# A change to a kernel

A Trainium2 kernel in raw Bass. Each change is traced through the code before it is run; then its result is given, and at the end why.

## The inputs

The reference program's inputs, by name, type and shape:

~~~text
x: float32 [4, 512, 512]
ctx_1024: float32 [4, 512, 256]
L0_attn_weight_qkv: float32 [768, 512]
L0_attn_weight_proj: float32 [512, 512]
L0_xattn_in_proj_w: float32 [512, 256]
L0_xattn_conv_w: float32 [512, 4]
L0_xattn_conv_b: float32 [512]
L0_xattn_x_proj_w: float32 [48, 512]
L0_xattn_dt_proj_w: float32 [512, 16]
L0_xattn_dt_proj_b: float32 [512]
L0_xattn_A_log: float32 [512, 16]
L0_xattn_D: float32 [512]
L0_ffn_lut: float32 [16]
L0_ffn_gate_idx: int32 [1376, 512]
L0_ffn_up_idx: int32 [1376, 512]
L0_ffn_down_idx: int32 [512, 1376]
~~~

## The kernel

This version passes the check below. Parts that the changes do not touch are left out, as marked.

~~~python
import concourse.bass as bass
from concourse import mybir
from contextlib import ExitStack
S, L, H = 4, 512, 512
QT, HD = 4, 32
DM, DI, DS, DR, TAPS = 256, 512, 16, 16, 4
P = 128
LQ = L // S
ET = DI // P
HT = H // P
CR = 4
DR_RING = 6
ST_RING = 6
F = 1376
FT = -(-F // P)
FLAST = F - (FT - 1) * P
EPS = 1e-5
MASKED = -1e30
def decoder_kernel(nc, xT, x, ctxT, wqkvT, wpT, ipT, chan, xpT, dtT, lut, idx, ident_c, headsum_c, spread_c,
                   pick_c, out):
    f32, bf16, i32 = mybir.dt.float32, mybir.dt.bfloat16, mybir.dt.int32
    ALU, ACT, AX = mybir.AluOpType, mybir.ActivationFunctionType, mybir.AxisListType
    x1_scratch = nc.dram_tensor("x1_scratch", [S, L, H], f32, kind="Internal").ap()
    y_scratch = nc.dram_tensor("y_scratch", [S, DI, L], f32, kind="Internal").ap()
    c_scratch = nc.dram_tensor("c_scratch", [S, DS, L], f32, kind="Internal").ap()
    x2_scratch = nc.dram_tensor("x2_scratch", [S, L, H], f32, kind="Internal").ap()
    wd_scratch = nc.dram_tensor("wd_scratch", [FT, P, H], f32, kind="Internal").ap()
    top = ExitStack()
    with top:
        def sem(name, ctx=top):
            return ctx.enter_context(nc.semaphore(name))
        ident = top.enter_context(nc.sbuf_tensor("ident", [P, P], f32))
        banks = top.enter_context(nc.psum_tensor("banks", [P, 8, 512], f32))
        stats = top.enter_context(nc.sbuf_tensor("stats", [P, 4, 6], f32))
        meanvar = top.enter_context(nc.sbuf_tensor("meanvar", [P, 4, 2], f32))
        vareps = top.enter_context(nc.sbuf_tensor("vareps", [P, 4], f32))
        rstd = top.enter_context(nc.sbuf_tensor("rstd", [P, 4], f32))
        shift = top.enter_context(nc.sbuf_tensor("shift", [P, 4], f32))
        minus_half = top.enter_context(nc.sbuf_tensor("minus_half", [P, 4], f32))
        stage1(nc, top, ident, banks, (stats, meanvar, vareps, rstd, shift, minus_half), xT, x, ctxT, wqkvT, wpT,
               ipT, chan, xpT, dtT, ident_c, x1_scratch, y_scratch, c_scratch)
        stage234(nc, top, ident, banks, (stats, meanvar, vareps, rstd, shift, minus_half), lut, idx,
                 x1_scratch, y_scratch, x2_scratch, wd_scratch, out)
def stage1(nc, top, ident, banks, ln, xT, x, ctxT, wqkvT, wpT, ipT, chan, xpT, dtT, ident_c, x1_scratch,
           y_scratch, c_scratch):
    f32 = mybir.dt.float32
    ALU, ACT, AX = mybir.AluOpType, mybir.ActivationFunctionType, mybir.AxisListType
    stats, meanvar, vareps, rstd, shift, minus_half = ln
    ctx = ExitStack()
    with ctx:
        def sb(name, shape, dt=f32):
            return ctx.enter_context(nc.sbuf_tensor(name, shape, dt))
        def sem(name):
            return ctx.enter_context(nc.semaphore(name))
        NH = 4 * QT
        wqkv = sb("wqkv", [P, HT, 6 * P])
        wp = sb("wp", [P, QT, H])
        ip = sb("ip", [P, DM // P, DI])
        ch = sb("ch", [P, ET, TAPS + 3 + DS])
        xp_w = sb("xp_w", [P, ET, 3 * DS])
        dt_w = sb("dt_w", [DR, DI])
        negA = sb("negA", [P, ET, DS])
        ctx_sb = sb("ctx_sb", [P, DM // P, L])
        xT_sb = sb("xT_sb", [P, HT, S, LQ])
        x_sb = sb("x_sb", [P, S, H])
        q = sb("q", [P, S, H])
        kv = sb("kv", [P, S, 2 * P])
        prod_a = sb("prod_a", [P, 4, H])
        prod_b = sb("prod_b", [P, 3, H])
        score = sb("score", [P, S, S, NH])
        prob = sb("prob", [P, S, S, NH])
        rowmax = sb("rowmax", [P, S, NH])
        rowsum = sb("rowsum", [P, S, NH])
        rowinv = sb("rowinv", [P, S, NH])
        attT = sb("attT", [P, S, QT, LQ])
        conv_in = sb("conv_in", [P, ET, TAPS - 1 + L])
        conv_acc = sb("conv_acc", [P, ET, L])
        expneg = sb("expneg", [P, ET, L])
        u = sb("u", [P, 2, ET, L])
        delta = sb("delta", [P, 2, ET, L])
        bc_rows = sb("bc_rows", [2 * DS, L])
        dt_lo = sb("dt_lo", [DR, L])
        BT = sb("BT", [P, 2, S, DS])
        duT = sb("duT", [P, S, DI])
        scaled = sb("scaled", [P, 2, S, DI])
        crep = sb("crep", [P, CR, L])
        decay = sb("decay", [P, DR_RING, L])
        state = sb("state", [P, ST_RING, L])
        relu = conv_in[:, :, TAPS - 1:]
        du = expneg
        conv_w = lambda et, j: ch[:, et, j:j + 1]
        conv_b = lambda et: ch[:, et, TAPS:TAPS + 1]
        dt_b = lambda et: ch[:, et, TAPS + 1:TAPS + 2]
        skip_d = lambda et: ch[:, et, TAPS + 2:TAPS + 3]
        a_log = ch[:, :, TAPS + 3:TAPS + 3 + DS]
        (ip_in, ch_in, wqkv_in, w_in, ctx_in, xT_in, x_in, negA_ready, setup_done, half_ready, inproj_out, xp_ready,
         conv_tap, u_ready, xproj_out, bc_ready, bt_out, bt_ready, delta_out, abs_ready, expneg_ready, relu_ready,
         onep_ready, ln_ready, corr_ready, base_ready, delta_ready, du_ready, duT_out, duT_ready, scaled_ready,
         decay_ready, dbu_out, scan_ready, hc_ready, nsum_done, y_ready, kv_out, kv_ready, q_out, q_ready, prod_ready,
         score_ready, max_ready, sub_ready, exp_ready, sum_ready, inv_ready, prob_ready, pv_step, att_out, attT_ready,
         proj_out, res_ready, stat_ready, mv_ready, ve_ready, rstd_ready, shift_ready, x1_ready, c_stored, x1_out,
         y_out) = [sem(n) for n in (
             "ip_in ch_in wqkv_in w_in ctx_in xT_in x_in negA_ready setup_done half_ready inproj_out xp_ready "
             "conv_tap u_ready xproj_out bc_ready bt_out bt_ready delta_out abs_ready expneg_ready relu_ready "
             "onep_ready ln_ready corr_ready base_ready delta_ready du_ready duT_out duT_ready scaled_ready "
             "decay_ready dbu_out scan_ready hc_ready nsum_done y_ready kv_out kv_ready q_out q_ready prod_ready "
             "score_ready max_ready sub_ready exp_ready sum_ready inv_ready prob_ready pv_step att_out attT_ready "
             "proj_out res_ready stat_ready mv_ready ve_ready rstd_ready shift_ready x1_ready c_stored x1_out "
             "y_out").split()]
        crep_in = [sem(f"crep_in{r}") for r in range(CR)]
        UN = DS * ET
        UNITS = S * UN
        LAG = 4
        N_W = 4
        DOWN = (3, 2, 1, 0)
        nth = lambda s: S - 1 - s
        PV = ([(3, j) for j in range(4)] + [(3, "half"), (3, "sum")] + [(2, j) for j in range(3)]
              + [(2, "half"), (2, "sum")] + [(1, 0), (1, 1), (1, "sum"), (0, 0)])
        PV_DONE = {3: PV.index((3, "sum")) + 1, 2: PV.index((2, "sum")) + 1, 1: PV.index((1, "sum")) + 1,
                   0: len(PV)}
        N_PV = len(PV)
        CONV = [(0, 0), (0, 1), (1, 0), (1, 1), (0, 2), (2, 0), (0, 3), (2, 1), (1, 2), (3, 0), (1, 3), (3, 1), (2, 2),
                (2, 3), (3, 2), (3, 3)]
        conv_count = lambda j, et: CONV.index((j, et)) + 1
        RAMP_JOBS = ([("in", 0, et) for et in range(ET)] + [("kv", 0, s) for s in range(S)] + [("q", 0, 3)]
                     + [("xp", 0, 0), ("bt", 0, 0)] + [("dt", 0, et) for et in range(ET)]
                     + [("q", 0, 2), ("q", 0, 1), ("q", 0, 0)] + [("duT", 0, lc) for lc in range(S)])
        EARLY_ATT = {(2, 0): 3, (2, 2): 2, (3, 0): 1, (3, 2): 0}
        JOBS_AT = {(0, 1): ("in", 0), (0, 3): ("in", 1), (1, 1): ("in", 2), (1, 3): ("in", 3),
# ... lines 130 to 133 left out
                   (10, 1): ("proj", 3), (11, 1): ("proj", 2), (12, 1): ("proj", 1), (13, 1): ("proj", 0),
                   (13, 3): ("duT", 0), (14, 0): ("duT", 1), (14, 1): ("duT", 2), (14, 2): ("duT", 3),
                   (15, 0): ("att", 3), (15, 1): ("att", 2), (15, 2): ("att", 1), (15, 3): ("att", 0)}
        def jobs_of(b, n, et):
            out = []
            if b == 0 and (n, et) in EARLY_ATT:
                out.append(("att", 0, EARLY_ATT[n, et]))
            if (n, et) in JOBS_AT:
                kind, i = JOBS_AT[n, et]
                if kind == "proj":
                    out.append((kind, b, i))
                elif b + 1 < S:
                    out.append((kind, b + 1, i))
            return out
        ORDERED = RAMP_JOBS + [job for b in range(S) for n in range(DS) for et in range(ET) for job in jobs_of(b, n, et)]
        bank_of = lambda job: 2 + ORDERED.index(job) % 2
        with nc.Block() as block:
            @block.sync
            def _(sp):
                def load_ctx(m):
                    if m:
                        sp.wait_ge(inproj_out, ET * m)
                    sp.dma_start(ctx_sb[:], ctxT.rearrange("(t p) (b l) -> p t b l", p=P, b=S)[:, :, m, :])\
                        .then_inc(ctx_in, 16)
                def load_xT(c):
                    if c:
                        sp.wait_ge(q_out, S * c)
                        sp.wait_ge(kv_out, S * c)
                    for t in range(HT):
                        source = xT.rearrange("(t p) (s c l) -> t p s c l", p=P, s=S, c=S)[t, :, :, c, :]
                        sp.dma_start(xT_sb[:, t], source).then_inc(xT_in, 16)
                def load_x(c):
                    if c:
                        sp.wait_ge(x1_out, 16 * c)
                    sp.dma_start(x_sb[:], x.rearrange("s (c p) h -> p s c h", p=P)[:, :, c, :]).then_inc(x_in, 16)
                def store_c(m):
                    sp.wait_ge(bc_ready, 2 * m + 1)
                    sp.dma_start(c_scratch[m], bc_rows[DS:2 * DS, :]).then_inc(c_stored, 16)
                def repeat_c(g):
                    m, n = divmod(g, DS)
                    if n == 0:
                        sp.wait_ge(c_stored, 16 * (m + 1))
                    if g >= CR:
                        sp.wait_ge(hc_ready, ET * (g - CR) + ET)
                    sp.dma_start(crep[:, g % CR, :], c_scratch[m, n:n + 1, :].to_broadcast([P, L]))\
                        .then_inc(crep_in[g % CR], 16)
                def store_x1(c):
                    sp.wait_ge(x1_ready, S * c + S)
                    sp.dma_start(x1_scratch.rearrange("s (c p) h -> p s c h", p=P)[:, :, c, :], x_sb[:])\
                        .then_inc(x1_out, 16)
                def store_y(m):
                    sp.wait_ge(y_ready, ET * m + ET)
                    sp.dma_start(y_scratch.rearrange("b (t p) l -> p b t l", p=P)[:, m], u[:, m % 2])\
                        .then_inc(y_out, 16)
# ... lines 188 to 195 left out
                for b in range(S):
                    for n in range(DS):
                        g = DS * b + n + CR - 1
                        if n == 0:
                            if b == 0:
                                load_xT(1)
                            else:
                                store_x1(b - 1)
                        if n == 1 and b:
                            load_x(b)
                            store_y(b - 1)
                        if n == 3 and b + 2 < S:
                            load_ctx(b + 2)
                        if n == 6 and b + 1 < S:
                            store_c(b + 1)
                        if n == 11 and b + 2 < S:
                            load_xT(b + 2)
                        if g < DS * S:
# ... lines 214 to 217 left out
                sp.wait_ge(y_out, 16 * S)
            @block.tensor
            def _(pe):
                mm = nc.tensor.matmul
                def wait_for_bank(job):
                    at = ORDERED.index(job)
# ... lines 224 to 236 left out
                    elif kind == "dt":
                        pe.wait_ge(relu_ready, ET * m + i + 1)
                    elif kind == "duT":
                        pe.wait_ge(duT_ready, S * m + i + 1)
                    elif kind == "att":
                        pe.wait_ge(attT_ready, S * m + nth(i) + 1)
                    else:
                        pe.wait_ge(res_ready, S * m + nth(i) + 1)
                def in_proj(m, et, bank):
                    if et == 0:
                        pe.wait_ge(ctx_in, 16 * m + 16)
                    for t in range(DM // P):
                        last = mm(banks[:, bank, :], ip[:, t, et * P:(et + 1) * P], ctx_sb[:, t, :],
                                  start=t == 0, stop=t == DM // P - 1)
                    last.then_inc(inproj_out, 1)
                def project_kv(c, s, bank):
                    if s == 0:
                        pe.wait_ge(xT_in, 64 * c + 64)
                        pe.wait_ge(wqkv_in, 16)
                    for t in range(HT):
                        last = mm(banks[:, bank, 0:2 * P], xT_sb[:, t, s, :], wqkv[:, t, QT * P:6 * P],
                                  start=t == 0, stop=t == HT - 1)
                    last.then_inc(kv_out, 1)
                def project_q(c, s, bank):
                    for t in range(HT):
                        last = mm(banks[:, bank, :], xT_sb[:, t, s, :], wqkv[:, t, 0:QT * P],
                                  start=t == 0, stop=t == HT - 1)
                    last.then_inc(q_out, 1)
                def x_proj(m, bank):
                    pe.wait_ge(w_in, 16 * N_W)
                    pe.wait_ge(u_ready, ET * m + ET)
                    for et in range(ET):
                        last = mm(banks[0:3 * DS, bank, :], xp_w[:, et, :], u[:, m % 2, et, :],
                                  start=et == 0, stop=et == ET - 1)
                    last.then_inc(xproj_out, 1)
                def b_transposed(m, bank):
                    pe.wait_ge(bc_ready, 2 * m + 1)
                    for lc in range(S):
                        last = nc.tensor.transpose(banks[:, bank, lc * DS:(lc + 1) * DS],
                                                   bc_rows[0:DS, lc * LQ:(lc + 1) * LQ], ident[0:DS, 0:DS])
                    last.then_inc(bt_out, 1)
                def delta_mm(m, et, bank):
                    pe.wait_ge(bc_ready, 2 * m + 2)
                    mm(banks[:, bank, :], dt_w[:, et * P:(et + 1) * P], dt_lo[:], start=True, stop=True)\
                        .then_inc(delta_out, 1)
                def du_transposed(m, lc, bank):
                    pe.wait_ge(du_ready, ET * m + ET)
                    for et in range(ET):
                        last = nc.tensor.transpose(banks[:, bank, et * P:(et + 1) * P],
                                                   du[:, et, lc * LQ:(lc + 1) * LQ], ident[:])
                    last.then_inc(duT_out, 1)
                def attention_transposed(c, s, bank):
                    pe.wait_ge(pv_step, N_PV * c + PV_DONE[s])
                    for t in range(QT):
                        last = nc.tensor.transpose(banks[:, bank, t * LQ:(t + 1) * LQ], q[:, s, t * P:(t + 1) * P],
                                                   ident[:])
                    last.then_inc(att_out, 1)
                def project(c, s, bank):
                    pe.wait_ge(attT_ready, S * c + nth(s) + 1)
                    for t in range(QT):
                        last = mm(banks[:, bank, :], attT[:, s, t, :], wp[:, t, :], start=t == 0, stop=t == QT - 1)
                    last.then_inc(proj_out, 1)
                def do_job(job):
                    kind, m, i = job
                    wait_for_bank(job)
                    bank = bank_of(job)
                    if kind == "in":
                        in_proj(m, i, bank)
                    elif kind == "kv":
                        project_kv(m, i, bank)
                    elif kind == "q":
                        project_q(m, i, bank)
                    elif kind == "xp":
                        x_proj(m, bank)
                    elif kind == "bt":
                        b_transposed(m, bank)
                    elif kind == "dt":
                        delta_mm(m, i, bank)
                    elif kind == "duT":
                        du_transposed(m, i, bank)
                    elif kind == "att":
                        attention_transposed(m, i, bank)
                    else:
                        project(m, i, bank)
                def input_transposed(k):
                    g, et = divmod(k, ET)
                    if et == 0:
                        pe.wait_ge(scaled_ready, S * g + S)
                    if k >= 2:
                        pe.wait_ge(scan_ready, k - 1)
                    for lc in range(S):
                        last = nc.tensor.transpose(banks[:, k % 2, lc * LQ:(lc + 1) * LQ],
                                                   scaled[:, g % 2, lc, et * P:(et + 1) * P], ident[:])
                    last.then_inc(dbu_out, 1)
                def add_to_sum(k):
                    b, n, et = k // UN, k // ET % DS, k % ET
                    if n == 0 and b:
                        pe.wait_ge(y_ready, ET * (b - 1) + et + 1)
                    pe.wait_ge(hc_ready, k + 1)
                    mm(banks[:, 4 + et, :], ident[:], state[:, k % ST_RING, :], start=n == 0, stop=n == DS - 1)\
                        .then_inc(nsum_done, 1)
                pe.wait_ge(ip_in, 16)
                for job in RAMP_JOBS:
                    do_job(job)
                for k in range(UNITS):
                    input_transposed(k)
                    for job in jobs_of(k // UN, k // ET % DS, k % ET):
                        do_job(job)
                    if k >= LAG:
                        add_to_sum(k - LAG)
                for k in range(UNITS - LAG, UNITS):
                    add_to_sum(k)
            @block.scalar
            def _(act):
                A = nc.scalar.activation
                act.dma_start(ch[:], chan).then_inc(ch_in, 16)
                act.dma_start(wqkv[:], wqkvT.rearrange("(t p) n -> p t n", p=P)).then_inc(wqkv_in, 16)
                act.dma_start(xp_w[:], xpT.rearrange("(t p) n -> p t n", p=P)).then_inc(w_in, 16)
                act.dma_start(dt_w[:], dtT).then_inc(w_in, 16)
                act.dma_start(ident[:], ident_c).then_inc(w_in, 16)
                act.dma_start(wp[:], wpT.rearrange("(t p) n -> p t n", p=P)).then_inc(w_in, 16)
                act.wait_ge(ch_in, 16)
                A(negA[:], a_log, ACT.Exp).then_inc(negA_ready, 1)
                def keep_in(m, et):
                    if et == 0 and m:
                        act.wait_ge(delta_ready, ET * m)
                    act.wait_ge(inproj_out, ET * m + et + 1)
                    A(conv_in[:, et, TAPS - 1:], banks[:, bank_of(("in", m, et)), :], ACT.Copy).then_inc(xp_ready, 1)
                def keep_kv(c, s):
                    if s == 0 and c:
                        act.wait_ge(pv_step, N_PV * c)
                    act.wait_ge(kv_out, S * c + s + 1)
                    A(kv[:, s, :], banks[:, bank_of(("kv", c, s)), 0:2 * P], ACT.Copy).then_inc(kv_ready, 1)
                def keep_q(c, s):
                    if s == S - 1 and c:
                        act.wait_ge(att_out, S * c)
                    act.wait_ge(q_out, S * c + nth(s) + 1)
                    A(q[:, s, :], banks[:, bank_of(("q", c, s)), :], ACT.Copy).then_inc(q_ready, 1)
                def silu_u(m):
                    if m >= 2:
                        act.wait_ge(y_out, 16 * (m - 1))
                    for et in range(ET):
                        act.wait_ge(conv_tap, 16 * m + conv_count(TAPS - 1, et))
                        A(u[:, m % 2, et, :], conv_acc[:, et, :], ACT.Silu).then_inc(u_ready, 1)
                def keep_bc(m):
                    bank = bank_of(("xp", m, 0))
                    if m:
                        act.wait_ge(c_stored, 16 * m)
                        act.wait_ge(bt_out, m)
                    act.wait_ge(xproj_out, m + 1)
                    A(bc_rows[:], banks[0:2 * DS, bank, :], ACT.Copy).then_inc(bc_ready, 1)
                    A(dt_lo[:], banks[2 * DS:3 * DS, bank, :], ACT.Copy).then_inc(bc_ready, 1)
                def keep_bt(m):
                    act.wait_ge(bt_out, m + 1)
                    A(BT[:, m % 2].rearrange("p c n -> p (c n)"), banks[:, bank_of(("bt", m, 0)), 0:S * DS], ACT.Copy)\
                        .then_inc(bt_ready, 1)
                def absolute(m, et):
                    if et == 0 and m:
                        act.wait_ge(duT_out, S * m)
                    act.wait_ge(delta_out, ET * m + et + 1)
                    A(expneg[:, et, :], banks[:, bank_of(("dt", m, et)), :], ACT.Abs, bias=dt_b(et))\
                        .then_inc(abs_ready, 1)
                def exp_negative(m):
                    act.wait_ge(abs_ready, ET * m + ET)
                    A(expneg[:], expneg[:], ACT.Exp, scale=-1.0).then_inc(expneg_ready, 1)
                def log_onep(m):
                    act.wait_ge(onep_ready, m + 1)
                    A(delta[:, m % 2], conv_acc[:], ACT.Ln).then_inc(ln_ready, 1)
                def keep_duT(m, lc):
                    if lc == 0 and m:
                        act.wait_ge(scaled_ready, S * DS * m)
                    act.wait_ge(duT_out, S * m + lc + 1)
                    A(duT[:, lc, :], banks[:, bank_of(("duT", m, lc)), :], ACT.Copy).then_inc(duT_ready, 1)
                def exp_scores(c):
                    act.wait_ge(sub_ready, c + 1)
                    A(prob[:], prob[:], ACT.Exp, scale=float(HD) ** -0.5).then_inc(exp_ready, 1)
                def keep_attT(c, s):
                    if s == S - 1 and c:
                        act.wait_ge(proj_out, S * c)
                    act.wait_ge(att_out, S * c + nth(s) + 1)
                    A(attT[:, s].rearrange("p t l -> p (t l)"), banks[:, bank_of(("att", c, s)), :], ACT.Copy)\
                        .then_inc(attT_ready, 1)
                def scale_input(g):
                    m, n = divmod(g, DS)
                    if n == 0:
                        act.wait_ge(duT_ready, S * m + S)
                        act.wait_ge(bt_ready, m + 1)
                    if g >= 2:
                        act.wait_ge(dbu_out, ET * (g - 2) + ET)
                    for lc in range(S):
                        A(scaled[:, g % 2, lc, :], duT[:, lc, :], ACT.Copy, scale=BT[:, m % 2, lc, n:n + 1])\
                            .then_inc(scaled_ready, 1)
                def decays(g):
                    m, n = divmod(g, DS)
                    for et in range(ET):
                        k = ET * g + et
                        if n == 0:
                            act.wait_ge(delta_ready, ET * m + et + 1)
                        if k >= DR_RING:
                            act.wait_ge(scan_ready, k - DR_RING + 1)
                        A(decay[:, k % DR_RING, :], delta[:, m % 2, et, :], ACT.Exp, scale=negA[:, et, n:n + 1])\
                            .then_inc(decay_ready, 1)
                for et in range(ET):
                    keep_in(0, et)
                keep_kv(0, 0)
                keep_kv(0, 1)
                silu_u(0)
                keep_kv(0, 2)
                keep_kv(0, 3)
                keep_q(0, 3)
                keep_bc(0)
                keep_bt(0)
                for et in range(ET):
                    absolute(0, et)
                exp_negative(0)
                keep_q(0, 2)
                keep_q(0, 1)
                log_onep(0)
                keep_q(0, 0)
                act.wait_ge(setup_done, 3)
                for et in range(S):
# ... lines 458 to 461 left out
                for b in range(S):
                    more = b + 1 < S
                    m = c = b + 1
                    for n in range(DS):
                        if more:
# ... lines 467 to 485 left out
                            elif n == 8:
                                log_onep(m)
                        if b and n == 0:
                            for s in DOWN[1:]:
                                keep_attT(b, s)
                        g = DS * b + n + 1
                        if g < DS * S and n < DS - 1:
                            scale_input(g)
                        if more:
                            if n == 6:
                                absolute(m, 0)
                            elif n == 14:
                                keep_duT(m, 0)
                                keep_duT(m, 1)
                        if g < DS * S and n < DS - 1:
                            decays(g)
                        if more:
# ... lines 503 to 536 left out
            def _(dve):
                V = nc.vector
                def conv(m, i):
                    j, et = CONV[i]
                    tap = conv_in[:, et, j:j + L]
                    if j == 0:
                        if et == 0 and m:
                            dve.wait_ge(ln_ready, m)
                        dve.wait_ge(xp_ready, ET * m + et + 1)
# ... lines 546 to 551 left out
                def positive(m, et):
                    dve.wait_ge(abs_ready, ET * m + et + 1)
                    V.tensor_scalar(relu[:, et, :], banks[:, bank_of(("dt", m, et)), :], dt_b(et), 0.0, ALU.add,
                                    ALU.max).then_inc(relu_ready, 1)
                def one_plus(m):
                    dve.wait_ge(expneg_ready, m + 1)
                    V.tensor_scalar(conv_acc[:], expneg[:], 1.0, None, ALU.add).then_inc(onep_ready, 1)
                def correction(m):
                    dve.wait_ge(onep_ready, m + 1)
                    V.scalar_tensor_tensor(expneg[:], conv_acc[:], -1.0, expneg[:], ALU.add, ALU.subtract)\
                        .then_inc(corr_ready, 1)
                def softplus_base(m):
                    dve.wait_ge(corr_ready, m + 1)
                    dve.wait_ge(relu_ready, ET * m + ET)
                    V.tensor_tensor(relu, relu, expneg[:], ALU.subtract).then_inc(base_ready, 1)
                def softplus(m, et):
                    dve.wait_ge(base_ready, m + 1)
                    dve.wait_ge(ln_ready, m + 1)
                    V.tensor_tensor(delta[:, m % 2, et, :], delta[:, m % 2, et, :], relu[:, et, :], ALU.add)\
                        .then_inc(delta_ready, 1)
                def delta_u(m, et):
                    dve.wait_ge(delta_ready, ET * m + et + 1)
                    V.tensor_tensor(du[:, et, :], delta[:, m % 2, et, :], u[:, m % 2, et, :], ALU.mult)\
                        .then_inc(du_ready, 1)
                def head_sums(c, i):
                    buf = prod_a if i in (3, 1) else prod_b
                    dve.wait_ge(prod_ready, S * c + nth(i) + 1)
                    V.tensor_reduce(score[:, i, 0:i + 1, :], buf[:, 0:i + 1, :].rearrange("p j (h d) -> p j h d", d=HD),
                                    AX.X, ALU.add).then_inc(score_ready, 1)
                def softmax_difference(c):
                    dve.wait_ge(score_ready, S * c + S)
                    V.tensor_reduce(rowmax[:], score[:].rearrange("p i j h -> p i h j"), AX.X, ALU.max)\
                        .then_inc(max_ready, 1)
                    dve.wait_ge(max_ready, c + 1)
                    V.tensor_tensor(prob[:], score[:], rowmax[:].unsqueeze(2).to_broadcast([P, S, S, NH]),
                                    ALU.subtract).then_inc(sub_ready, 1)
                def softmax_quotient(c):
                    dve.wait_ge(exp_ready, c + 1)
                    V.tensor_reduce(rowsum[:], prob[:].rearrange("p i j h -> p i h j"), AX.X, ALU.add)\
                        .then_inc(sum_ready, 1)
                    dve.wait_ge(sum_ready, c + 1)
                    V.reciprocal(rowinv[:], rowsum[:]).then_inc(inv_ready, 1)
                    dve.wait_ge(inv_ready, c + 1)
                    V.tensor_tensor(prob[:], prob[:], rowinv[:].unsqueeze(2).to_broadcast([P, S, S, NH]), ALU.mult)\
                        .then_inc(prob_ready, 1)
                def residual(c, s):
                    dve.wait_ge(proj_out, S * c + nth(s) + 1)
                    if s == S - 1:
                        dve.wait_ge(x_in, 16 * c + 16)
                    V.tensor_tensor(x_sb[:, s, :], banks[:, bank_of(("proj", c, s)), :], x_sb[:, s, :], ALU.add)\
                        .then_inc(res_ready, 1)
                    dve.wait_ge(res_ready, S * c + nth(s) + 1)
                    V.bn_stats(stats[:, s, :], x_sb[:, s, :]).then_inc(stat_ready, 1)
                    dve.wait_ge(stat_ready, S * c + nth(s) + 1)
                    V.bn_aggr(meanvar[:, s, :], stats[:, s, :]).then_inc(mv_ready, 1)
                def variance(c):
                    dve.wait_ge(mv_ready, S * c + S)
                    V.tensor_scalar(vareps[:], meanvar[:, :, 1], EPS, None, ALU.add).then_inc(ve_ready, 1)
                def mean_shift(c):
                    dve.wait_ge(rstd_ready, c + 1)
                    V.scalar_tensor_tensor(shift[:], meanvar[:, :, 0], -1.0, rstd[:], ALU.mult, ALU.mult)\
                        .then_inc(shift_ready, 1)
                def normalized(c, s):
                    dve.wait_ge(shift_ready, c + 1)
                    V.tensor_scalar(x_sb[:, s, :], x_sb[:, s, :], rstd[:, s:s + 1], shift[:, s:s + 1],
                                    ALU.mult, ALU.add).then_inc(x1_ready, 1)
                def scan(k):
                    dve.wait_ge(dbu_out, k + 1)
                    dve.wait_ge(decay_ready, k + 1)
                    if k >= ST_RING:
                        dve.wait_ge(nsum_done, k - ST_RING + 1)
                    V.tensor_tensor_scan(state[:, k % ST_RING, :], decay[:, k % DR_RING, :], banks[:, k % 2, :], 0.0,
                                         ALU.mult, ALU.add).then_inc(scan_ready, 1)
                def skip_add(b, et):
                    dve.wait_ge(nsum_done, UN * b + UN - ET + et + 1)
                    V.scalar_tensor_tensor(u[:, b % 2, et, :], u[:, b % 2, et, :], skip_d(et), banks[:, 4 + et, :],
                                           ALU.mult, ALU.add).then_inc(y_ready, 1)
# ... lines 629 to 650 left out
                for b in range(S):
                    more = b + 1 < S
                    m = c = b + 1
                    for n in range(DS):
                        for et in range(ET):
                            at = (n, et)
                            scan(UN * b + ET * n + et)
                            if b == 0 and at == (0, 0):
                                softmax_quotient(0)
                            if b:
# ... lines 661 to 730 left out
            def _(pool):
                G = nc.gpsimd
                def head_products(c, i):
                    buf = prod_a if i in (3, 1) else prod_b
                    if i == S - 1:
                        pool.wait_ge(kv_ready, S * c + S)
                    if i < 2:
                        pool.wait_ge(score_ready, S * c + nth(i + 2) + 1)
                    pool.wait_ge(q_ready, S * c + nth(i) + 1)
                    shape = [P, i + 1, QT, P]
                    G.tensor_tensor(buf[:, 0:i + 1, :].rearrange("p j (t d) -> p j t d", d=P),
                                    q[:, i, :].rearrange("p (t d) -> p t d", d=P).unsqueeze(1).to_broadcast(shape),
                                    kv[:, 0:i + 1, 0:P].unsqueeze(2).to_broadcast(shape), ALU.mult)\
                        .then_inc(prod_ready, 1)
                def weighted_values(c, at):
# ... lines 746 to 749 left out
                    if what in ("half", "sum"):
                        pool.wait_ge(pv_step, N_PV * c + at)
                    if i == 3 and what == "half":
                        G.tensor_tensor(buf[:, 0:2, :], buf[:, 0:2, :], buf[:, 2:4, :], ALU.add).then_inc(pv_step, 1)
                    elif what == "half":
# ... lines 755 to 768 left out
                def output_product(k):
                    g, et = divmod(k, ET)
                    if et == 0:
                        pool.wait_ge(crep_in[g % CR], 16 * (g // CR) + 16)
                    pool.wait_ge(scan_ready, k + 1)
                    G.tensor_tensor(state[:, k % ST_RING, :], state[:, k % ST_RING, :], crep[:, g % CR, :], ALU.mult)\
                        .then_inc(hc_ready, 1)
                def inverse_root(c):
                    pool.wait_ge(ve_ready, c + 1)
                    if c:
                        pool.wait_ge(x1_ready, S * c)
                    G.tensor_tensor(rstd[:], vareps[:], minus_half[:], ALU.pow).then_inc(rstd_ready, 1)
# ... lines 781 to 784 left out
                for b in range(S):
                    more = b + 1 < S
                    c = b + 1
                    for n in range(DS):
                        for et in range(ET):
                            at = (n, et)
                            output_product(UN * b + ET * n + et)
                            if b == 0 and 1 <= ET * n + et:
                                for at_pv in range(2 * (ET * n + et) - 2, min(2 * (ET * n + et), N_PV)):
                                    weighted_values(0, at_pv)
# ... lines 795 to 807 left out
def stage234(nc, top, ident, banks, ln, lut, idx, x1_scratch, y_scratch, x2_scratch, wd_scratch, out):
    f32, f32r, i32 = mybir.dt.float32, mybir.dt.float32r, mybir.dt.int32
    ALU, ACT, AX = mybir.AluOpType, mybir.ActivationFunctionType, mybir.AxisListType
    stats, meanvar, vareps, rstd, shift, minus_half = ln
    ctx = ExitStack()
    with ctx:
        def sb(name, shape, dt=f32):
            return ctx.enter_context(nc.sbuf_tensor(name, shape, dt))
        def sem(name):
            return ctx.enter_context(nc.semaphore(name))
# ... lines 818 to 835 left out
        WD, HG, HTILE = FT * H, 512, FT * P
# ... lines 837 to 860 left out
        TT = S * L // P
        GT = 4
        TB = S * L // 512
        RR = 4
        LEAF_ROLE = [0, 1, 2, 3, 1, 3, 2, 4]
        MUX = [(0, 1, 1), (2, 3, 1), (0, 2, 2), (1, 3, 1), (2, 4, 1), (1, 2, 2), (0, 1, 3)]
        MUX_LEAVES = [2, 4, 4, 6, 7, 7, 7]
        MUX_AFTER = {2: 2, 5: 5, 6: 6}
        LEAF_AFTER = {4: 1, 5: 2, 6: 3}
        LEAF_AFTER_LAST = {1: 5, 2: 4, 3: 6}
        ROLES = [(None, 0, 1, 3, 2), (None, 2, 3, 1, 0)]
        def buffer(role, c, parity):
            return leaf[:, ROLES[parity][role], :] if role else w32[:, c, :]
        def X2T_BANK(b, ht):
            return (6 + ht) % 8 if b < 3 else 6 + ht % 2
        ORDER = [("split", 4), ("split", 5), ("norm", 0), ("norm", 1), ("split", 6), ("norm", 2), ("norm", 3),
# ... lines 877 to 880 left out
        with nc.Block() as block:
            @block.sync
            def _(sp):
                def load_idx(f, c):
                    sp.dma_start(idx_sb[:, c, :], idx[f, :, c * H:(c + 1) * H]).then_inc(idx_in[c], 16)
                def next_idx(f, c):
                    sp.wait_ge(mux_ready, f * 21 + 7 * c + 7)
                    load_idx(f + 1, c)
                def store_x2(b):
                    sp.wait_ge(x2_ready, b * 4 + 4)
                    sp.dma_start(x2_scratch[b].rearrange("(t p) h -> p t h", p=P), x1b[b]).then_inc(x2_out, 16)
                def store_wd(f):
                    sp.wait_ge(mux_ready, f * 21 + 21)
                    sp.dma_start(wd_scratch[f], w32[:, 2, :]).then_inc(wd_stored, 16)
# ... lines 895 to 932 left out
                sp.wait_ge(stored, TT * 16)
            @block.tensor
            def _(pe):
                mm = nc.tensor.matmul
                def residual(b):
                    pe.wait_ge(x1_in[b], 16)
                    for lt in range(4):
                        if b:
                            pe.wait_ge(x2_ready, (b - 1) * 4 + lt + 1)
                        mm(banks[:, 2 + lt, :], ident[:], x1b[b][:, lt, :], start=True, stop=False)
                        if lt == 0:
                            pe.wait_ge(gated, b + 1)
                        for et in range(4):
                            last = mm(banks[:, 2 + lt, et * P:(et + 1) * P], yb[b][:, et, lt * P:(lt + 1) * P],
                                      ident[:], start=False, stop=et == 3)
                        last.then_inc(sum_out, 1)
                def x2_over(b):
                    pe.wait_ge(x2_ready, b * 4 + 4)
                    for ht in range(4):
                        if b:
                            pe.wait_ge(x2lo_ready, b * 4 + ht - (1 if b == 3 and ht >= 2 else 3))
                        for lt in range(4):
                            last = nc.tensor.transpose(banks[:, X2T_BANK(b, ht), lt * P:(lt + 1) * P],
                                                       x1b[b][:, lt, ht * P:(ht + 1) * P], ident[:])
                        last.then_inc(x2T_out, 1)
# ... lines 958 to 985 left out
                def down(bank, f, hi, lo):
                    rows = P if f < FT - 1 else FLAST
                    for n, (h, w) in enumerate(((hi, wd[0]), (hi, wd[1]), (lo, wd[0]))):
                        last = mm(banks[:, bank, :], h[0:rows], w[0:rows, f, :],
                                  start=f == 0 and n == 0, stop=f == FT - 1 and n == 2)
                    return last
# ... lines 992 to 1001 left out
                def four_tiles(t0, first=False):
                    for d in range(4):
                        pe.wait_ge(hlo_ready, t0 + d - GT + 1)
                        if not first:
                            pe.wait_ge(res_ready, t0 + d - 3)
                        for f in range(FT):
                            last = down(4 + d, f, h_hi[d % 2][:, f, :], h_lo[d % 2][:, f, :])
                        last.then_inc(down_out, 1)
# ... lines 1010 to 1013 left out
            def _(act):
                A = nc.scalar.activation
                def gates(b):
                    act.wait_ge(x1_in[b], 16)
                    if b >= 2:
                        act.wait_ge(gated, b - 1)
                    A(gate[b % 2], x1b[b], ACT.Silu).then_inc(gate_ready, 1)
                def norm_apply(b):
                    act.wait_ge(shift_ready, b + 1)
                    for lt in range(4):
                        A(x1b[b][:, lt, :], banks[:, 2 + lt, :], ACT.Identity, bias=shift[:, lt:lt + 1],
                          scale=rstd[:, lt:lt + 1]).then_inc(x2_ready, 1)
                def x2T_hi(b):
                    for ht in range(HT):
                        act.wait_ge(x2T_out, b * 4 + ht + 1)
                        A(x2T[:, 0, ht, b * 512:(b + 1) * 512], banks[:, X2T_BANK(b, ht), :], ACT.Copy)\
                            .then_inc(x2hi_ready, 1)
                def leaves(f, c, par, js=range(7), first=False):
# ... lines 1032 to 1034 left out
                    for j in js:
# ... lines 1036 to 1045 left out
                        A(buffer(LEAF_ROLE[j], c, parity), bit0[:, parity, :], ACT.Identity,
                          bias=table[:, 2 * j:2 * j + 1], scale=table_gap[:, j:j + 1]).then_inc(leaf_ready, 1)
                        if j == 3 and c:
                            act.wait_ge(mux_ready, n7)
                            if not first and not isinstance(f, int) or isinstance(f, int) and f >= 2:
                                act.wait_ge(gate_up_out, f * 4 - 4)
                            A(wgu[:, par, c - 1, 0, :], w32[:, c - 1, :], ACT.Copy).then_inc(whi_ready, 1)
                def silus(f, tb):
                    act.wait_ge(gate_up_out, f * 4 + tb + 1)
                    if not isinstance(f, int) or f or tb >= 2:
                        act.wait_ge(h_ready, f * 4 + tb - 1)
                    A(silu[:, tb % 2, :], banks[:, 2 * tb, :], ACT.Silu).then_inc(silu_ready, 1)
# ... lines 1058 to 1074 left out
                def tile(f, par):
                    for c in range(3):
                        leaves(f + 1, c, par)
                        silus(f, c)
                    silus(f, 3)
# ... lines 1080 to 1087 left out
                for f in range(FT):
                    act.wait_ge(wd_in[f % 3], 16 * (f // 3 + 1))
                    A(wd[0][:, f, :], w32[:, f % 3, :], ACT.Copy).then_inc(wdhi_ready, 1)
                    if f >= 2:
                        act.wait_ge(group_step, f - 1)
                    A(hg[f % 2][0], hT[:, f, 0:GT * P], ACT.Copy).then_inc(hghi_ready, 1)
                for what, t in ORDER:
                    if what == "split":
                        if t >= GT + 2:
                            act.wait_ge(down_out, t - 1)
                        A(h_hi[t % 2], hT[:, :, t * P:(t + 1) * P], ACT.Copy).then_inc(hhi_ready, 1)
                    else:
                        act.wait_ge(shift4_ready, t + 1)
                        A(res[:, t % RR, :], res[:, t % RR, :], ACT.Identity, bias=shift[:, t % 4:t % 4 + 1],
                          scale=rstd[:, t % 4:t % 4 + 1]).then_inc(out_ready, 1)
            @block.vector
            def _(dve):
                V = nc.vector
                def take_bit(k, f, c, parity):
                    if k == 0:
                        dve.wait_ge(idx_in[c], f * 16 + 16)
                    else:
                        if not (isinstance(f, int) and f == 0 and c == 0):
                            dve.wait_ge(mux_ready, f * 21 + 7 * c - 7 + 4 + k)
                    dst = bits[:, k - 1, :] if k else bit0[:, parity, :]
                    V.tensor_scalar(dst, idx_sb[:, c, :], 1 << k, None, ALU.bitwise_and).then_inc(bits_ready, 1)
# ... lines 1114 to 1131 left out
                def norm_factors(b):
                    for lt in range(4):
                        dve.wait_ge(sum_out, b * 4 + lt + 1)
                        V.bn_stats(stats[:, lt, :], banks[:, 2 + lt, :]).then_inc(stat_ready, 1)
                    for lt in range(4):
                        dve.wait_ge(stat_ready, b * 4 + lt + 1)
                        V.bn_aggr(meanvar[:, lt, :], stats[:, lt, :]).then_inc(mv_ready, 1)
                    dve.wait_ge(mv_ready, b * 4 + 4)
                    V.tensor_scalar(vareps[:], meanvar[:, :, 1], EPS, None, ALU.add).then_inc(ve_ready, 1)
                    dve.wait_ge(rstd_ready, b + 1)
                    V.scalar_tensor_tensor(shift[:], meanvar[:, :, 0], -1.0, rstd[:], ALU.mult, ALU.mult)\
                        .then_inc(shift_ready, 1)
                def x2T_lo(b):
                    for ht in range(HT):
                        dve.wait_ge(x2hi_ready, b * 4 + ht + 1)
                        V.tensor_tensor(x2T[:, 1, ht, b * 512:(b + 1) * 512], banks[:, X2T_BANK(b, ht), :],
                                        x2T[:, 0, ht, b * 512:(b + 1) * 512].bitcast(f32), ALU.subtract)\
                            .then_inc(x2lo_ready, 1)
# ... lines 1150 to 1161 left out
                def inner(f, tb):
                    dve.wait_ge(silu_ready, f * 4 + tb + 1)
                    V.tensor_tensor(hT[:, f, tb * 512:(tb + 1) * 512], silu[:, tb % 2, :],
                                    banks[:, 2 * tb + 1, :], ALU.mult).then_inc(h_ready, 1)
                def tile(f, par, last=False):
                    for c in range(3):
                        select(f + 1, c, par, last=last and c == 2)
                        inner(f, c)
                    inner(f, 3)
# ... lines 1171 to 1208 left out
            def _(pool):
                G = nc.gpsimd
                def stage2_rstd(b):
                    pool.wait_ge(ve_ready, b + 1)
                    if b:
                        pool.wait_ge(x2_ready, 4 * b)
                    G.tensor_tensor(rstd[:], vareps[:], minus_half[:], ALU.pow).then_inc(rstd_ready, 1)
                def gate_y(b):
                    pool.wait_ge(gate_ready, b + 1)
                    pool.wait_ge(y_in[b], 16)
                    G.tensor_tensor(yb[b], yb[b], gate[b % 2], ALU.mult).then_inc(gated, 1)
                def top_and_leaf7(f, c, par):
                    parity = (par + c) % 2
                    pool.wait_ge(idx_in[c], f * 16 + 16)
                    if not (isinstance(f, int) and f == 0 and c == 0):
                        pool.wait_ge(mux_ready, f * 21 + 7 * c)
                    G.tensor_tensor(pool_wait_here[:, 0:1], minus_half[:, 0:1], minus_half[:, 0:1], ALU.add)
                    G.tensor_scalar(bits[:, 2, :], idx_sb[:, c, :], 8, None, ALU.is_ge).then_inc(top_ready, 1)
                    pool.wait_ge(bits_ready, f * 9 + 3 * c + 1)
                    G.tensor_tensor(pool_wait_here[:, 1:2], minus_half[:, 0:1], minus_half[:, 0:1], ALU.add)
                    G.tensor_scalar(buffer(4, c, parity), bit0[:, parity, :], table_gap[:, 7:8], table[:, 14:15],
                                    ALU.mult, ALU.add).then_inc(leaf7_ready, 1)
                def low_part(f, c, par):
                    if c:
                        pool.wait_ge(whi_ready, f * 2 + c)
                        G.tensor_tensor(wgu[:, par, c - 1, 1, :], w32[:, c - 1, :],
                                        wgu[:, par, c - 1, 0, :].bitcast(f32), ALU.subtract).then_inc(wlo_ready, 1)
# ... lines 1236 to 1249 left out
                def tile(f, par):
                    for c in range(3):
                        top_and_leaf7(f, c, par)
                        low_part(f, c, par)
# ... lines 1254 to 1265 left out
def kernel(**inputs):
# ... lines 1267 to 1270 left out
    def arr(name):
        return np.asarray(inputs[name])
# ... lines 1273 to 1279 left out
    def tiles(w):
        return np.concatenate([w, w[:FT * P - F]], axis=0).reshape(FT, P, H)
# ... lines 1282 to 1292 left out
    pick = np.tile(np.eye(32), (3, 1)).astype(ml_dtypes.bfloat16)
# ... lines 1294 to 1312 left out
    for name, a in arrays.items():
        a = arrays[name] = np.ascontiguousarray(a)
        args[name] = nc.dram_tensor(f"in_{name}", a.shape, mybir.dt.from_np(a.dtype), kind="ExternalInput").ap()
    out = nc.dram_tensor("out_0", (S, L, H), mybir.dt.float32, kind="ExternalOutput").ap()
# ... lines 1317 to 1320 left out
~~~

## The check

Each version is built for the chip and then run in the instruction-level simulator with its race detector on. The run must end, and the outputs must be finite and agree with the reference within bounds. A version can fail by a data race, a semaphore race, a deadlock, NaN or inf, wrong values, a read of memory that it has not written, or a refusal by the build. The simulator fills memory that was never written with NaN and refuses most reads of bytes that still belong to an earlier tile. The race detector takes semaphore waits and drains, with what follows from them, as order. Queue order serves between TensorE's matmuls and transposes, except in the row-tile case below; on another engine it does not order a compute instruction's write after an earlier compute instruction's read, whatever the distance. It also counts as data races, when nothing orders them, two engines on one PSUM bank and 32-partition quadrant, reads included; two matmuls from different row tiles of one tiling mode into one bank and quadrant; and two Pool instructions in which different Q7 cores both read or both write the same 16 partitions, the cores being counted from each operand's start partition. A wait on an engine's compute instruction covers its earlier compute instructions. Most reads of SBUF or PSUM bytes last written under another tensor's name are refused, padding included.

## Change 1, to the kernel above

~~~diff
--- before.py
+++ after.py
@@ -82,7 +82,7 @@
         dt_lo = sb("dt_lo", [DR, L])
         BT = sb("BT", [P, 2, S, DS])
         duT = sb("duT", [P, S, DI])
-        scaled = sb("scaled", [P, 2, S, DI])
+        diag_b = sb("diag_b", [P, 2, S, LQ])
         crep = sb("crep", [P, CR, L])
         decay = sb("decay", [P, DR_RING, L])
         state = sb("state", [P, ST_RING, L])
@@ -325,8 +325,8 @@
                     if k >= 2:
                         pe.wait_ge(scan_ready, k - 1)
                     for lc in range(S):
-                        last = nc.tensor.transpose(banks[:, k % 2, lc * LQ:(lc + 1) * LQ],
-                                                   scaled[:, g % 2, lc, et * P:(et + 1) * P], ident[:])
+                        last = mm(banks[:, k % 2, lc * LQ:(lc + 1) * LQ], duT[:, lc, et * P:(et + 1) * P],
+                                  diag_b[:, g % 2, lc, :], start=True, stop=True)
                     last.then_inc(dbu_out, 1)
                 def add_to_sum(k):
                     b, n, et = k // UN, k // ET % DS, k % ET
@@ -424,7 +424,7 @@
                     if g >= 2:
                         act.wait_ge(dbu_out, ET * (g - 2) + ET)
                     for lc in range(S):
-                        A(scaled[:, g % 2, lc, :], duT[:, lc, :], ACT.Copy, scale=BT[:, m % 2, lc, n:n + 1])\
+                        A(diag_b[:, g % 2, lc, :], ident[:], ACT.Copy, scale=BT[:, m % 2, lc, n:n + 1])\
                             .then_inc(scaled_ready, 1)
                 def decays(g):
                     m, n = divmod(g, DS)
~~~

### Trace

1. Hunks in order.
 - Allocation: `scaled` [P,2,S,DI] leaves and `diag_b` [P,2,S,LQ] comes.
 - PE `input_transposed`: four transposes of `scaled` become four matmuls, with `duT[:, lc, et*P:(et+1)*P]` stationary and `diag_b[:, g % 2, lc, :]` moving, into bank k % 2.
 - ACT `scale_input`: writes `diag_b` from `ident` scaled by `BT` instead of `scaled` from `duT`. The semaphores `scaled_ready`, `dbu_out` and `scan_ready` keep their counts.

2. Space. `scaled` took 2·4·512·4 = 16384 bytes per partition and `diag_b` takes 2·4·128·4 = 4096. The total shrinks. No printed line outside the hunks names `scaled`.

3. Shapes and values. LQ = 128. The stationary operand is [128 l, 128 channels] and the moving one [128 l, 128 l']. The Trainium skill's TensorE page gives a matmul as `lhsT.T @ rhs`, so out[channel, l'] = duT[l', channel]·B[l'], the same block the transpose gave. Both operands are fp32 in SBUF, and the output is 128 fp32 columns of one bank. Does `start=True` four times in one bank hurt? It clears written bits, not data, and each block is a single start/stop matmul on its own columns, so nothing accumulates. Clean.

4. New read of `ident` by ACT. It arrives by `act.dma_start(ident[:], ident_c).then_inc(w_in, 16)`, and ACT shows no wait on `w_in`. Is it ordered? `x_proj` does `pe.wait_ge(w_in, 16 * N_W)` before incrementing `xproj_out`, and `keep_bc(0)` waits `xproj_out` ≥ 1 on ACT ahead of `scale_input`, which itself waits `bt_ready`. The chain closes it.

5. `diag_b` slots. For g=0 and g=1 both slots are fresh; g=2 waits `dbu_out` ≥ 4, so the matmuls k=0..3 that read slot 0 are done; g=15 waits `dbu_out` ≥ 56, covering g=13. PE waits `scaled_ready` ≥ 4g+4 before reading. Both directions are closed.

6. `duT`, write before read. For g=0 PE waits `scaled_ready` ≥ 4, and ACT issued those only after `duT_ready` ≥ 4. For g=16 `scale_input` waits `duT_ready` ≥ 8. Good for the new contents.

7. `duT`, read before overwrite. Its reader was ACT's `scale_input`; now PE reads it for every unit. The overwrite is `keep_duT(m, lc)`, guarded by `act.wait_ge(scaled_ready, S * DS * m)` and `act.wait_ge(duT_out, S * m + lc + 1)`. Does either cover PE's reads of the old batch? Take b=0, m=1.
 - ACT at n=14: `scale_input(15)` waits `dbu_out` ≥ 4·13+4 = 56, so k ≤ 55 has finished. Its four increments bring `scaled_ready` to 64.
 - Then `keep_duT(1, 0)` waits `scaled_ready` ≥ 64 (met by ACT's own writes) and `duT_out` ≥ 5.
 - PE: `(13, 3): ("duT", 0)` puts job duT 0 right after `input_transposed(55)`. `duT_out` = 5 therefore covers k ≤ 55.
 - The units k=56..63 (n=14, 15) come later on PE and still read `duT[:, 0, ...]` of batch 0.

8. Could another wait order k=56 ahead of the write? `decays(14)`, issued earlier, waits at most `scan_ready` ≥ 59−6+1 = 54, so scan 53. The `keep_duT(1, 0)` call stands before `decays(15)` in the n=14 pass. The elided lines in that ACT loop before `scale_input` belong to branches such as `elif n == 8`; the printed n=14 work has no wait for `dbu_out` beyond 56. In the other direction, k=56 waits `scaled_ready` ≥ 60 and `scan_ready` ≥ 55, neither produced by `keep_duT(1, 0)`. So ACT's write of `duT[:, 0, :]` and PE's read of it in k=56 are unordered both ways.

9. The same holds for `keep_duT(1, 1)`: `duT_out` ≥ 6 follows k=56, while k=57 onward still reads `duT[:, 1]`. Later units of n=14 and n=15 may even be placed after the overwrite through bank waits (`wait_for_bank` is partly left out), which would feed batch 1's du into batch 0: wrong numbers as well.

10. Weighing. The arithmetic, the `diag_b` ring and the `ident` read hold. The guard on overwriting `duT` still counts ACT's scaling, though the last reader is now PE, which would need `dbu_out` to reach 64. The unordered pair at k=56 exists on every schedule, as the waits decide it, and it is met before outputs are compared. A data race on `duT` is forecast, with wrong values behind it.

Verdict before the run: it fails with a data race (chance of passing: 3 in 100).

### Result

The version failed with a data race.

~~~text
RaceCondition: Single-core race (core 0)
WRITE(duT) without proper synchronization with prior op READ(duT) which is PE instruction #433, but this WRITE is only synchronized with PE instructions through #431.
Prior Instruction I-880 :  PE Matmult wait:S[scan_ready]>=55 out=[dt.float32@banks_set:[[4096, 128], [1, 128]]] in=[dt.float32@diag_b_set:[[1024, 128], [1, 128]], dt.float32@duT_set:[[2048, 128], [1, 128]]] start_tensor_calc=True stop_tensor_calc=True tile_size=(128, 128) tile_position=(0, 0) 
Current Instruction I-3053 : ACT Activation wait:S[duT_out]>=5 out=[dt.float32@duT_set:[[2048, 128], [1, 512]]] in=[dt.float32@banks_set+1024:[[4096, 128], [1, 512]], 0, 1, 0] func=ActivationFunctionType.Copy  update:S[duT_ready]++1
~~~

## Trying a fix

Step 7 found it: PE #433, waiting `scan_ready` ≥ 55, is the `lc` 0 matmul of k=56, and the ACT write with `duT_out` ≥ 5 is `keep_duT(1, 0)`. Waiting for `dbu_out` ≥ 64 there would deadlock before `decays(15)`, so `duT` needs two batch slots.

~~~diff
--- before.py
+++ after.py
@@ -82,5 +82,5 @@
         dt_lo = sb("dt_lo", [DR, L])
         BT = sb("BT", [P, 2, S, DS])
-        duT = sb("duT", [P, S, DI])
+        duT = sb("duT", [P, 2, S, DI])
         diag_b = sb("diag_b", [P, 2, S, LQ])
         crep = sb("crep", [P, CR, L])
@@ -326,5 +326,5 @@
                         pe.wait_ge(scan_ready, k - 1)
                     for lc in range(S):
-                        last = mm(banks[:, k % 2, lc * LQ:(lc + 1) * LQ], duT[:, lc, et * P:(et + 1) * P],
+                        last = mm(banks[:, k % 2, lc * LQ:(lc + 1) * LQ], duT[:, g // DS % 2, lc, et * P:(et + 1) * P],
                                   diag_b[:, g % 2, lc, :], start=True, stop=True)
                     last.then_inc(dbu_out, 1)
@@ -404,8 +404,8 @@
                     A(delta[:, m % 2], conv_acc[:], ACT.Ln).then_inc(ln_ready, 1)
                 def keep_duT(m, lc):
-                    if lc == 0 and m:
-                        act.wait_ge(scaled_ready, S * DS * m)
+                    if lc == 0 and m >= 2:
+                        act.wait_ge(dbu_out, UN * (m - 1))
                     act.wait_ge(duT_out, S * m + lc + 1)
-                    A(duT[:, lc, :], banks[:, bank_of(("duT", m, lc)), :], ACT.Copy).then_inc(duT_ready, 1)
+                    A(duT[:, m % 2, lc, :], banks[:, bank_of(("duT", m, lc)), :], ACT.Copy).then_inc(duT_ready, 1)
                 def exp_scores(c):
                     act.wait_ge(sub_ready, c + 1)
~~~

Batch m now writes the slot that batch m−2 used, and `dbu_out` ≥ 64(m−1) covers every matmul that read it. At n=14 `scale_input` has already waited for more, so no cycle is added. `duT` and `diag_b` take 16384 + 4096 bytes per partition, below the 24576 of `duT` and `scaled` in the passing kernel. The left-out lines likely only call `keep_duT`; a direct use of `duT` there is the remaining risk. Chance of passing: 91 in 100.

The patched version passed the check.

The run confirms the patch on the check; it was not run on a chip. It cures the fault: batch 1 no longer writes what units 56 to 63 still read. It gives up 8192 of the 12288 bytes per partition that the change had saved, and no overlap. The new `dbu_out` wait states an order that, at n=14, `scale_input` already supplies, so no run shows that it is needed.

## Why change 1 failed

A write must be ordered after earlier reads on another engine: the check's race detector takes only waits and drains, with what follows from them, as that order. In the first kernel ACT itself read `duT`, and `scaled_ready` counted those reads. A run on a chip could go wrong too: the Trainium skill says that engines run in parallel and that unsynchronised access to the same memory is a real hazard. Late units could multiply batch 1's values (not run).

The trace in hindsight. The forecast was right. Steps 7 and 8 decided it, and both hold: the message names the pair they left unordered. Step 8 leaned on left-out ACT lines ("belong to branches such as"), a guess; the message settles it. Step 9's wrong values were not run. They are likely, since the `duT` 2 job shares the bank of `duT` 0 and its bank wait probably needs `duT_ready` first. That job stands at `(14, 1)`, and so runs after unit 57, `input_transposed` coming before the jobs: units 58 to 63 would then follow the overwrite of block 0. The patched version's two slots remove that as well.

To carry over. When a change moves a read of a buffer to another engine, recheck the order of the buffer's next overwrite: waits or explicit drains, with what follows from them, must place it after the new reader's reads (here a wait through `dbu_out`); a count of the old reader's work (`scaled_ready`) need not do so. Where such a wait would hold up work that the reader itself needs, a second slot for the buffer is one way out.
